# Finer split of the last image's final convolution step, add and store across engines

A Trainium2 kernel in raw Bass, reviewed for correctness before it was run.

## The reference

~~~python
import numpy as np
import jax
import jax.numpy as jnp
def _softmax(x, axis=-1):
    return jax.nn.softmax(x, axis=axis)
def _gelu(x):
    return jax.nn.gelu(x, approximate=True)
def _silu(x):
    return jax.nn.silu(x)
def _sigmoid(x):
    return jax.nn.sigmoid(x)
def _layernorm(x, axis=-1, eps=1e-05):
    m = jnp.mean(x, axis=axis, keepdims=True)
    v = jnp.var(x, axis=axis, keepdims=True)
    return (x - m) / jnp.sqrt(v + eps)
def _scatter_add(tgt, idx, src, axis=0):
    return tgt.at[idx].add(src)
def _segment_sum(src, seg, n):
    return jax.ops.segment_sum(src, seg, n)
kernel_name = 'mk_conv_preact_d1_conv_nchw128_r4_928f8c'
def setup_inputs(seed: int=0):
    np.random.seed(seed)
    _w = jnp.asarray
    def _rec_inputs():
        import jax
        import jax.numpy as jnp
        _gk = jax.random.key(seed)
        x = -7.109e-05 + 0.9999 * jax.random.normal(jax.random.fold_in(_gk, 1), (8, 32, 64, 64), jnp.float32)
        return x
    x = _rec_inputs()
    def _L0_conv_setup():
        import jax, jax.numpy as jnp
        import numpy as np
        B, C, H, W = (8, 32, 64, 64)
        KERNELS = [1, 3, 5]
        def _dwconv(x, w, k):
            return jax.lax.conv_general_dilated(x, w, window_strides=(1, 1), padding=[(k // 2, k // 2), (k // 2, k // 2)], dimension_numbers=('NCHW', 'OIHW', 'NCHW'), feature_group_count=x.shape[1])
        key = jax.random.key(seed)
        ks = jax.random.split(key, 5)
        x = jax.random.normal(ks[0], (B, C, H, W), jnp.float32)
        w1 = jax.random.normal(ks[1], (4 * C, 1, 1, 1), jnp.float32) * 0.2
        w3 = jax.random.normal(ks[2], (4 * C, 1, 3, 3), jnp.float32) * 0.1
        w5 = jax.random.normal(ks[3], (4 * C, 1, 5, 5), jnp.float32) * 0.05
        w_proj = jax.random.normal(ks[4], (4 * C, 12 * C, 1, 1), jnp.float32) * 0.02
        return {'x': x, 'w1': w1, 'w3': w3, 'w5': w5, 'w_proj': w_proj}
    _L0_conv_all = _L0_conv_setup()
    _L0_conv_in = {k: v for k, v in _L0_conv_all.items() if k in ('w1', 'w3', 'w5', 'w_proj')}
    del _L0_conv_all
    return {'x': x, 'L0_conv_w1': _L0_conv_in['w1'], 'L0_conv_w3': _L0_conv_in['w3'], 'L0_conv_w5': _L0_conv_in['w5'], 'L0_conv_w_proj': _L0_conv_in['w_proj']}
def reference(x, L0_conv_w1, L0_conv_w3, L0_conv_w5, L0_conv_w_proj):
    import jax
    import jax.numpy as jnp
    def _L0_conv_ref(x, w1, w3, w5, w_proj):
        import jax, jax.numpy as jnp
        import numpy as np
        B, C, H, W = (8, 32, 64, 64)
        KERNELS = [1, 3, 5]
        def _dwconv(x, w, k):
            return jax.lax.conv_general_dilated(x, w, window_strides=(1, 1), padding=[(k // 2, k // 2), (k // 2, k // 2)], dimension_numbers=('NCHW', 'OIHW', 'NCHW'), feature_group_count=x.shape[1])
        xd = jnp.concatenate([x[:, :, 0::2, 0::2], x[:, :, 0::2, 1::2], x[:, :, 1::2, 0::2], x[:, :, 1::2, 1::2]], axis=1)
        feats = jnp.concatenate([_dwconv(xd, w1, 1), _dwconv(xd, w3, 3), _dwconv(xd, w5, 5)], axis=1)
        y = jnp.einsum('bchw,oc->bohw', feats, w_proj[:, :, 0, 0])
        c = y.shape[1] // 4
        ll, lh, hl, hh = jnp.split(y, 4, axis=1)
        out = jnp.zeros((y.shape[0], c, y.shape[2] * 2, y.shape[3] * 2), y.dtype)
        out = out.at[:, :, 0::2, 0::2].set(ll).at[:, :, 0::2, 1::2].set(lh).at[:, :, 1::2, 0::2].set(hl).at[:, :, 1::2, 1::2].set(hh)
        return out
    def _gn(v, G=32, eps=1e-05):
        B_, C_, H_, W_ = v.shape
        g = v.reshape(B_, G, C_ // G, H_, W_)
        m = jnp.mean(g, axis=(2, 3, 4), keepdims=True)
        s = jnp.var(g, axis=(2, 3, 4), keepdims=True)
        return ((g - m) / jnp.sqrt(s + eps)).reshape(v.shape)
    def _ln_c(v, eps=1e-06):
        m = jnp.mean(v, axis=1, keepdims=True)
        s = jnp.var(v, axis=1, keepdims=True)
        return (v - m) / jnp.sqrt(s + eps)
    def _ln_t(v, eps=1e-05):
        m = jnp.mean(v, axis=-1, keepdims=True)
        s = jnp.var(v, axis=-1, keepdims=True)
        return (v - m) / jnp.sqrt(s + eps)
    def _to_tokens(v):
        B_, C_, H_, W_ = v.shape
        return v.reshape(B_, C_, H_ * W_).transpose(0, 2, 1)
    def _from_tokens(t, like):
        B_, C_, H_, W_ = like.shape
        return t.transpose(0, 2, 1).reshape(B_, C_, H_, W_)
    x = x + _L0_conv_ref(_gn(x), L0_conv_w1, L0_conv_w3, L0_conv_w5, L0_conv_w_proj)
    return x
_drawn_inputs = setup_inputs
def setup_inputs(seed=0):
    import zlib
    import numpy as np
    out = dict(_drawn_inputs(seed))
    spreads = {}
    factors = {}
    for name, (base, spread) in spreads.items():
        noise = np.random.default_rng([zlib.crc32(name.encode()), seed]).standard_normal(out[name].shape)
        drawn = base * np.exp(spread * noise) if base else spread * noise
        out[name] = jnp.asarray(drawn.astype(out[name].dtype))
    for name, factor in factors.items():
        out[name] = (out[name] * factor).astype(out[name].dtype)
    return out
~~~

## The kernel before

This version passed the check below.

~~~python
from contextlib import ExitStack
import concourse.bass as bass
from concourse import mybir
ALU = mybir.AluOpType
ACT = mybir.ActivationFunctionType
F32 = mybir.dt.float32
F32R = mybir.dt.float32r
B, C, H, W = 8, 32, 64, 64
PH, PW = H // 2, W // 2
P = 4 * C
HALF = P // 2
PAIRS = B // 2
EPS = 1e-5
BANK_ROWS = 512 // PW
BANKS = PH // BANK_ROWS
PITCH = PW + 2
G_ROWS = PH + 4
G_SIZE = G_ROWS * PITCH + 4
S_SIZE = PH * PITCH + 4
INNER = [(0, 0)] + [(dy, dx) for dy in (-1, 0, 1) for dx in (-1, 0, 1) if (dy, dx) != (0, 0)]
RING = [(dy, dx) for dy in range(-2, 3) for dx in range(-2, 3) if max(abs(dy), abs(dx)) == 2]
EXTRA = [(1, 2), (-1, 2), (1, -2)]
EXTRA_OF = {0: EXTRA}
POOL_TAPS = [(0, 2), (-2, -2), (-2, 2), (2, -2), (2, 2), (-2, -1), (2, 1)]
POOL_N = [5, 5, 5, 6, 6, 6, 6, 6]
POOL_OF = [POOL_TAPS[:n] for n in POOL_N]
DVE_FIRST = (0, -2)
DVE_OF = [[DVE_FIRST] + [t for t in RING if t not in POOL_OF[b] + EXTRA_OF.get(b, []) + [DVE_FIRST]]
          for b in range(B)]
PE_TAPS = INNER + EXTRA
N_INNER, N_PE = len(INNER), len(PE_TAPS)
N_PROD = [len(taps) - 1 for taps in POOL_OF]
PROD_SIZE = max((PH - abs(dy)) * (PW - abs(dx)) for taps in POOL_OF for dy, dx in taps[1:])
LATE = (0, 1)
ADD_X_AT = [(4, 2), (6, 2), (7, 4)]
N_PADS = 7
PRODS = 10
TOP = BANK_ROWS + 1
WARM = (2, 2)
SUMS = 3
SLOTS = 4
def products_before(b):
    return sum(N_PROD[:b])
def steps_before(b):
    return sum(len(DVE_OF[n]) - 1 for n in range(b))
def w5_col(tap):
    return (tap[0] + 2) * 5 + tap[1] + 2
W3_AT, W1_AT = 25, 34
N_COEF = 35
def w3_col(tap):
    return W3_AT + (tap[0] + 1) * 3 + tap[1] + 1
def span(d, lo, hi):
    return max(lo, -d), min(hi, PH - d)
def build(nc, x, w1, w3, w5, wp, out):
    with ExitStack() as ctx:
        def sb(name, shape, dt):
            return ctx.enter_context(nc.sbuf_tensor(name, shape, dt))
        def ps(name, shape):
            return ctx.enter_context(nc.psum_tensor(name, shape, F32))
        def sem(name):
            return ctx.enter_context(nc.semaphore(name))
        X = sb("X", [P, PAIRS, PH, W], F32)
        Y = sb("Y", [P, 2, PH, PW, 2], F32)
        G = sb("G", [P, SLOTS, G_SIZE], F32)
        HI = sb("HI", [P, SLOTS, S_SIZE], F32R)
        LO = sb("LO", [P, SLOTS, S_SIZE], F32R)
        RING_SUM = sb("RING_SUM", [P, SUMS, PH, PW], F32)
        PROD = sb("PROD", [P, PRODS, PROD_SIZE], F32)
        F = sb("F", [P, 2, PH * PW], F32)
        wp_sb = sb("wp_sb", [P, 3 * P], F32)
        w_sb = sb("w_sb", [P, N_COEF], F32)
        coef = sb("coef", [P, N_COEF], F32)
        wpT = sb("wpT", [P, 3, P], F32)
        weff = sb("weff", [P, N_PE, P], F32)
        whi = sb("whi", [P, N_PE, P], F32R)
        wlo = sb("wlo", [P, N_PE, P], F32R)
        ident = sb("ident", [P, P], F32)
        ident_ph = sb("ident_ph", [P, P], F32)
        wp_ph = sb("wp_ph", [P, 3, P], F32)
        avg = sb("avg", [P, P], F32)
        mhalf = sb("mhalf", [P, PAIRS], F32)
        st = sb("st", [P, PAIRS, 4, 6], F32)
        agg = sb("agg", [P, PAIRS, 2], F32)
        dev = sb("dev", [P, PAIRS], F32)
        dev2 = sb("dev2", [P, PAIRS], F32)
        vare = sb("vare", [P, PAIRS], F32)
        rstd = sb("rstd", [P, PAIRS], F32)
        nbias = sb("nbias", [P, PAIRS], F32)
        YP = ps("YP", [P, 2, PH * PW])
        ACC = ps("ACC", [P, PH, PW])
        WT_PS = ps("WT_PS", [P, 512])
        SMALL = ps("SMALL", [P, 512])
        COEF_PS = SMALL[:, 0:N_COEF]
        COMB = [bank[:, 40:40 + 2 * PAIRS].rearrange("p (t s) -> p t s", s=2) for bank in (SMALL, SMALL, WT_PS, WT_PS)]
        x_loaded = [sem(f"x_loaded{t}") for t in range(PAIRS)]
        x_top = sem("x_top")
        wp_loaded, w_loaded = sem("wp_loaded"), sem("w_loaded")
        const_step, pads_zero = sem("const_step"), sem("pads_zero")
        permuted, g_top, hi_top = sem("permuted"), sem("g_top"), sem("hi_top")
        wt_ready, coef_ready = sem("wt_ready"), sem("coef_ready")
        wpT_ready, coef_copied = sem("wpT_ready"), sem("coef_copied")
        w5_scaled, weff_step = sem("w5_scaled"), sem("weff_step")
        whi_ready, wlo_ready, extra_ready = sem("whi_ready"), sem("wlo_ready"), sem("extra_ready")
        extra_low_ready = sem("extra_low_ready")
        bn_done, agg_done, comb_done = sem("bn_done"), sem("agg_done"), sem("comb_done")
        stat_step, rstd_done, stats_ready = sem("stat_step"), sem("rstd_done"), sem("stats_ready")
        stat_step_in = sem("stat_step_in")
        g_ready, hi_ready = sem("g_ready"), sem("hi_ready")
        neg_ready = sem("neg_ready")
        lo_ready = [sem(f"lo_ready{b}") for b in range(B)]
        first_prod, prod_ready, prod_added = sem("first_prod"), sem("prod_ready"), sem("prod_added")
        acc_step, late_done, f_ready = sem("acc_step"), sem("late_done"), sem("f_ready")
        last_bank = sem("last_bank")
        inner_done, conv_done, y_copied = sem("inner_done"), sem("conv_done"), sem("y_copied")
        half_added, last_added, stored = sem("half_added"), sem("last_added"), sem("stored")
        row_added = [sem(f"row_added{t}") for t in range(PAIRS - 1)]
        def image(tile, b, at, rows):
            size = rows * PITCH
            return tile[:, b % SLOTS, at:at + size].rearrange("p (r c) -> p r c", c=PITCH)
        def g_image(b, r0=0, r1=PH):
            return image(G, b, (2 + r0) * PITCH, r1 - r0)[:, :, 2:PITCH]
        def g_tap(b, tap, full=False):
            dy, dx = tap
            v = image(G, b, (2 + dy) * PITCH + 2 + dx, PH)[:, :, 0:PW]
            (r0, r1), (c0, c1) = ((0, PH), (0, PW)) if full else (span(dy, 0, PH), span(dx, 0, PW))
            return v[:, r0:r1, c0:c1]
        def part(tile, tap):
            (r0, r1), (c0, c1) = span(tap[0], 0, PH), span(tap[1], 0, PW)
            return tile[:, r0:r1, c0:c1]
        def prod(b, k):
            (r0, r1), (c0, c1) = span(POOL_OF[b][k + 1][0], 0, PH), span(POOL_OF[b][k + 1][1], 0, PW)
            return PROD[:, (products_before(b) + k) % PRODS, 0:(r1 - r0) * (c1 - c0)].rearrange("p (r c) -> p r c", c=c1 - c0)
        def s_image(tile, b, r0=0, r1=PH):
            return image(tile, b, r0 * PITCH, r1 - r0)[:, :, 2:PITCH]
        def of5(tap):
            return coef[:, w5_col(tap):w5_col(tap) + 1]
        block = ctx.enter_context(nc.Block())
        def load_x(eng, t, s, r0, r1):
            for par in range(2):
                for i in range(2):
                    p0 = HALF * par + C * i
                    src = x[2 * t + par].rearrange("c (h i) w -> i c h w", i=2)[i]
                    eng.dma_start(X[p0:p0 + C, t, r0:r1, :], src[:, r0:r1, :]).then_inc(s, 16)
        @block.sync
        def _(sp):
            load_x(sp, 0, x_top, 0, PH // 2)
            load_x(sp, 0, x_loaded[0], PH // 2, PH)
            for t in range(1, PAIRS):
                load_x(sp, t, x_loaded[t], 0, PH)
            def store(b, r0, r1):
                t, par = b // 2, b % 2
                for i in range(2):
                    p0 = HALF * par + C * i
                    dst = out[b].rearrange("c (h i) w -> i c h w", i=2)[i]
                    sp.dma_start(dst[:, r0:r1, :], X[p0:p0 + C, t, r0:r1, :]).then_inc(stored, 16)
            for t in range(PAIRS - 1):
                sp.wait_ge(row_added[t], 16)
                store(2 * t, 0, PH)
                store(2 * t + 1, 0, PH)
            for half in range(2):
                sp.wait_ge(half_added, half + 1)
                store(B - 2, half * BANK_ROWS, (half + 1) * BANK_ROWS)
            for half in range(2):
                sp.wait_ge(last_added, 2 * half + 2)
                store(B - 1, half * BANK_ROWS, (half + 1) * BANK_ROWS)
            sp.wait_ge(stored, 16 * (2 * B + 4))
        @block.gpsimd
        def _(pool):
            pool.memset(ident[:, :], 0.0).then_inc(const_step, 1)
            pool.memset(avg[:, :], 0.0).then_inc(const_step, 1)
            pool.wait_ge(const_step, 2)
            pool.affine_select(out=ident[:, :], in_=ident[:, :], compare_op=ALU.not_equal, fill=1.0,
                               base=0, pattern=[[-1, P]], channel_multiplier=1).then_inc(const_step, 1)
            pool.affine_select(out=avg[:, :], in_=avg[:, :], compare_op=ALU.not_equal, fill=0.5,
                               base=0, pattern=[[-1, P]], channel_multiplier=1).then_inc(const_step, 1)
            a = avg[:, :].rearrange("p (b i c) -> p b i c", b=2, i=2)
            for i in range(2):
                pool.wait_ge(const_step, 4 + i)
                pool.affine_select(out=a[:, :, i, :], in_=a[:, :, i, :], compare_op=ALU.not_equal, fill=0.5,
                                   base=-C * (1 - i), pattern=[[-HALF, 2], [-1, C]],
                                   channel_multiplier=1).then_inc(const_step, 1)
            pool.memset(mhalf[:, :], -0.5).then_inc(const_step, 1)
            for tile in (HI, LO):
                v = tile[:, :, 0:PH * PITCH].rearrange("p b (r c) -> p b r c", c=PITCH)
                pool.memset(v[:, :, :, 0:2].bitcast(F32), 0.0).then_inc(pads_zero, 1)
                pool.memset(tile[:, :, PH * PITCH:S_SIZE].bitcast(F32), 0.0).then_inc(pads_zero, 1)
            v = G[:, :, 0:G_ROWS * PITCH].rearrange("p b (r c) -> p b r c", c=PITCH)
            pool.memset(v[:, :, 2:PH + 2, 0:2], 0.0).then_inc(pads_zero, 1)
            pool.memset(G[:, :, 0:2 * PITCH], 0.0).then_inc(pads_zero, 1)
            pool.memset(G[:, :, (PH + 2) * PITCH:G_SIZE], 0.0).then_inc(pads_zero, 1)
            def inv_std(n, a, b):
                pool.wait_ge(const_step, 7)
                pool.wait_ge(stat_step, n)
                pool.tensor_tensor(rstd[:, a:b], vare[:, a:b], mhalf[:, a:b], ALU.pow).then_inc(rstd_done, 1)
            def sum_ring(b):
                pool.wait_ge(hi_ready, b + 1)
                if b == 0:
                    pool.tensor_tensor(s_image(LO, b), g_image(b), s_image(HI, b).bitcast(F32),
                                       ALU.subtract).then_inc(lo_ready[0], 1)
                else:
                    pool.wait_ge(pads_zero, N_PADS)
                    pool.wait_ge(neg_ready, b)
                    at, size = 2 * PITCH + 2, PH * PITCH - 2
                    pool.dma_start(LO[:, b % SLOTS, 2:2 + size], G[:, b % SLOTS, at:at + size],
                                   accum_op=ALU.add).then_inc(lo_ready[b], 16)
                pool.wait_ge(first_prod, b + 1)
                for k in range(N_PROD[b]):
                    pool.wait_ge(prod_ready, products_before(b) + k + 1)
                    if k > 0:
                        pool.wait_ge(prod_added, products_before(b) + k)
                    dst = part(RING_SUM[:, b % SUMS, :, :], POOL_OF[b][k + 1])
                    pool.tensor_tensor(dst, dst, prod(b, k), ALU.add).then_inc(prod_added, 1)
                    if (b, k) in ADD_X_AT:
                        add_x(ADD_X_AT.index((b, k)))
            def add_x(t):
                pool.wait_ge(y_copied, 4 * (t + 1))
                pool.dma_start(X[:, t, :, :].rearrange("p h w -> p (h w)"),
                               Y[:, t % 2, :, :, :].rearrange("p h w j -> p (h w j)"),
                               accum_op=ALU.add).then_inc(row_added[t], 16)
            inv_std(1, 0, 1)
            pool.wait_ge(extra_ready, 1)
            pool.tensor_tensor(wlo[:, N_INNER:N_PE, :], weff[:, N_INNER:N_PE, :],
                               whi[:, N_INNER:N_PE, :].bitcast(F32), ALU.subtract).then_inc(extra_low_ready, 1)
            pool.wait_ge(whi_ready, 1)
            pool.tensor_tensor(wlo[:, 0:N_INNER, :], weff[:, 0:N_INNER, :],
                               whi[:, 0:N_INNER, :].bitcast(F32), ALU.subtract).then_inc(wlo_ready, 1)
            sum_ring(0)
            inv_std(2, 1, 2)
            for b in range(1, B):
                sum_ring(b)
                if b == 1:
                    inv_std(3, 2, PAIRS)
            pool.wait_ge(y_copied, 2 * (B - 1))
            for half in range(2):
                rows = slice(half * BANK_ROWS, (half + 1) * BANK_ROWS)
                xr = X[0:HALF, PAIRS - 1, rows, :].rearrange("p h w -> p (h w)")
                yr = Y[0:HALF, (PAIRS - 1) % 2, rows, :, :].rearrange("p h w j -> p (h w j)")
                pool.tensor_tensor(xr, xr, yr, ALU.add).then_inc(half_added, 1)
        @block.scalar
        def _(act):
            act.dma_start(wp_sb[:, :], wp.rearrange("o c a b -> o (c a b)")).then_inc(wp_loaded, 16)
            act.dma_start(w_sb[:, 0:W3_AT], w5.rearrange("c a h w -> c (a h w)")).then_inc(w_loaded, 16)
            act.dma_start(w_sb[:, W3_AT:W1_AT], w3.rearrange("c a h w -> c (a h w)")).then_inc(w_loaded, 16)
            act.dma_start(w_sb[:, W1_AT:N_COEF], w1.rearrange("c a h w -> c (a h w)")).then_inc(w_loaded, 16)
            act.wait_ge(wt_ready, 1)
            for k in range(3):
                act.activation(wpT[:, k, :].rearrange("p (j i o) -> p j i o", j=2, i=2),
                               WT_PS[:, k * P:(k + 1) * P].rearrange("p (i j o) -> p j i o", j=2, i=2),
                               ACT.Copy).then_inc(wpT_ready, 1)
            act.wait_ge(wpT_ready, 3)
            act.wait_ge(coef_copied, 1)
            def scale_w5(n0, n1):
                for n in range(n0, n1):
                    act.activation(weff[:, n, :], wpT[:, 2, :], ACT.Copy,
                                   scale=of5(PE_TAPS[n])).then_inc(w5_scaled, 1)
            scale_w5(0, N_PE)
            act.wait_ge(w5_scaled, N_PE)
            act.activation(whi[:, N_INNER:N_PE, :], weff[:, N_INNER:N_PE, :], ACT.Copy).then_inc(extra_ready, 1)
            def normalise(b, r0, r1, done):
                if b >= SLOTS:
                    act.wait_ge(f_ready, b - SLOTS + 1)
                    act.wait_ge(lo_ready[b - SLOTS], 16 if b > SLOTS else 1)
                t, p0 = b // 2, HALF * (b % 2)
                rows = X[p0:p0 + HALF, t, r0:r1, :].rearrange("p h (w j) -> p h w j", j=2)
                for j in range(2):
                    act.activation(g_image(b, r0, r1)[HALF * j:HALF * (j + 1)], rows[:, :, :, j], ACT.Identity,
                                   bias=nbias[p0:p0 + HALF, t:t + 1],
                                   scale=rstd[p0:p0 + HALF, t:t + 1]).then_inc(done, 1)
            def split(b):
                act.wait_ge(g_ready, 2 * b + 2)
                if b >= SLOTS:
                    act.wait_ge(inner_done, b - SLOTS + 1)
                act.activation(s_image(HI, b), g_image(b), ACT.Copy).then_inc(hi_ready, 1)
                act.wait_ge(hi_ready, b + 1)
                act.activation(s_image(LO, b), s_image(HI, b).bitcast(F32), ACT.Copy,
                               scale=-1.0).then_inc(neg_ready, 1)
            def products(b):
                if b - SUMS in LATE:
                    act.wait_ge(f_ready, b - SUMS + 1)
                elif b > SUMS:
                    act.wait_ge(acc_step, steps_before(b - SUMS) + 1)
                act.activation(RING_SUM[:, b % SUMS, :, :], g_tap(b, POOL_OF[b][0], True), ACT.Copy,
                               scale=of5(POOL_OF[b][0])).then_inc(first_prod, 1)
                for k in range(N_PROD[b]):
                    if products_before(b) + k >= PRODS:
                        act.wait_ge(prod_added, products_before(b) + k - PRODS + 1)
                    act.activation(prod(b, k), g_tap(b, POOL_OF[b][k + 1]), ACT.Copy,
                                   scale=of5(POOL_OF[b][k + 1])).then_inc(prod_ready, 1)
            def copy_y(b):
                act.wait_ge(conv_done, b + 1)
                if b >= 4:
                    act.wait_ge(row_added[b // 2 - 2], 16)
                p0 = HALF * (b % 2)
                for j in range(2):
                    act.activation(Y[p0:p0 + HALF, b // 2 % 2, :, :, j],
                                   YP[HALF * j:HALF * (j + 1), b % 2, :].rearrange("p (h w) -> p h w", w=PW),
                                   ACT.Copy).then_inc(y_copied, 1)
            act.wait_ge(pads_zero, N_PADS)
            act.wait_ge(stats_ready, 1)
            normalise(0, 0, TOP, g_top)
            act.wait_ge(g_top, 2)
            act.activation(s_image(HI, 0, 0, TOP), g_image(0, 0, TOP), ACT.Copy).then_inc(hi_top, 1)
            normalise(0, TOP, PH, g_ready)
            act.wait_ge(g_ready, 2)
            act.activation(s_image(HI, 0, TOP, PH), g_image(0, TOP, PH), ACT.Copy).then_inc(hi_ready, 1)
            products(0)
            for b in range(1, B):
                if b >= 3:
                    copy_y(b - 3)
                if b in (2, 4):
                    act.wait_ge(stats_ready, b // 2 + 1)
                normalise(b, 0, PH, g_ready)
                split(b)
                products(b)
            copy_y(B - 3)
            copy_y(B - 2)
        @block.vector
        def _(dve):
            def permute(dst, src):
                dve.tensor_copy(dst.rearrange("p (j i c) -> p j i c", j=2, i=2),
                                src.rearrange("p (i j c) -> p j i c", i=2, j=2)).then_inc(permuted, 1)
            dve.wait_ge(const_step, 4)
            permute(ident_ph[:, :], ident[:, :])
            dve.wait_ge(wp_loaded, 16)
            for k in range(3):
                permute(wp_ph[:, k, :], wp_sb[:, k * P:(k + 1) * P])
            dve.wait_ge(coef_ready, 1)
            dve.tensor_copy(coef[:, :], COEF_PS).then_inc(coef_copied, 1)
            def bn(t, q0=0, q1=4):
                for q in range(q0, q1):
                    if t == 0 and q == 0:
                        dve.wait_ge(x_top, 64)
                    elif t == 0 and q == 2 or q == 0:
                        dve.wait_ge(x_loaded[t], 64)
                    rows = X[:, t, q * PH // 4:(q + 1) * PH // 4, :].rearrange("p h w -> p (h w)")
                    dve.bn_stats(st[:, t, q, :], rows).then_inc(bn_done, 1)
            def aggregate(t):
                dve.wait_ge(bn_done, 4 * t + 4)
                dve.bn_aggr(agg[:, t, :], st[:, t, :, :].rearrange("p q s -> p (q s)")).then_inc(agg_done, 1)
            def variance(n, a, b):
                dve.wait_ge(comb_done, n)
                dve.tensor_tensor(dev[:, a:b], agg[:, a:b, 0], COMB[a][:, a:b, 0], ALU.subtract).then_inc(stat_step_in, 1)
                dve.wait_ge(stat_step_in, 2 * n - 1)
                dve.tensor_tensor(dev2[:, a:b], dev[:, a:b], dev[:, a:b], ALU.mult).then_inc(stat_step_in, 1)
                dve.wait_ge(stat_step_in, 2 * n)
                dve.scalar_tensor_tensor(vare[:, a:b], dev2[:, a:b], EPS, COMB[a][:, a:b, 1],
                                         ALU.add, ALU.add).then_inc(stat_step, 1)
            def bias(n, a, b):
                dve.wait_ge(rstd_done, n)
                dve.scalar_tensor_tensor(nbias[:, a:b], COMB[a][:, a:b, 0], -1.0, rstd[:, a:b],
                                         ALU.mult, ALU.mult).then_inc(stats_ready, 1)
            def add_w3(*taps):
                for n in taps:
                    dve.wait_ge(w5_scaled, n + 1)
                    dve.scalar_tensor_tensor(weff[:, n, :], wpT[:, 1, :], coef[:, w3_col(INNER[n]):w3_col(INNER[n]) + 1],
                                             weff[:, n, :], ALU.mult, ALU.add).then_inc(weff_step, 1)
            dve.wait_ge(wpT_ready, 3)
            dve.wait_ge(coef_copied, 1)
            bn(0, 0, 2)
            add_w3(0, 1, 2)
            bn(0, 2, 4)
            aggregate(0)
            add_w3(3, 4)
            variance(1, 0, 1)
            add_w3(5, 6)
            bias(1, 0, 1)
            add_w3(7, 8)
            dve.scalar_tensor_tensor(weff[:, 0, :], wpT[:, 0, :], coef[:, W1_AT:W1_AT + 1],
                                     weff[:, 0, :], ALU.mult, ALU.add).then_inc(weff_step, 1)
            dve.wait_ge(weff_step, N_INNER + 1)
            dve.tensor_copy(whi[:, 0:N_INNER, :], weff[:, 0:N_INNER, :]).then_inc(whi_ready, 1)
            bn(1)
            def add_tap(b, k):
                tap, last = DVE_OF[b][k], len(DVE_OF[b]) - 1
                steps, f_image = steps_before(b), F[:, b % 2, :].rearrange("p (h w) -> p h w", w=PW)
                if k > 0:
                    dve.wait_ge(acc_step, steps + k)
                if k == 0 and b in LATE:
                    if b > 0:
                        dve.wait_ge(f_ready, b)
                    dve.wait_ge(g_ready, 2 * b + 2)
                    dve.tensor_scalar(ACC[:, :, :], g_tap(b, tap, True), of5(tap), None,
                                      ALU.mult).then_inc(acc_step, 1)
                elif k == 0:
                    dve.wait_ge(f_ready, b)
                    dve.wait_ge(prod_added, products_before(b + 1))
                    dve.scalar_tensor_tensor(ACC[:, :, :], g_tap(b, tap, True), of5(tap), RING_SUM[:, b % SUMS, :, :],
                                             ALU.mult, ALU.add).then_inc(acc_step, 1)
                elif k < last:
                    dve.scalar_tensor_tensor(part(ACC, tap), g_tap(b, tap), of5(tap), part(ACC, tap),
                                             ALU.mult, ALU.add).then_inc(acc_step, 1)
                elif b in LATE:
                    dve.scalar_tensor_tensor(part(ACC, tap), g_tap(b, tap), of5(tap), part(ACC, tap),
                                             ALU.mult, ALU.add).then_inc(late_done, 1)
                    dve.wait_ge(late_done, LATE.index(b) + 1)
                    if b >= 2:
                        dve.wait_ge(conv_done, b - 1)
                    dve.wait_ge(prod_added, products_before(b + 1))
                    dve.tensor_tensor(f_image, ACC[:, :, :], RING_SUM[:, b % SUMS, :, :], ALU.add).then_inc(f_ready, 1)
                else:
                    if b >= 2:
                        dve.wait_ge(conv_done, b - 1)
                    dve.scalar_tensor_tensor(f_image, g_tap(b, tap, True), of5(tap), ACC[:, :, :],
                                             ALU.mult, ALU.add).then_inc(f_ready, 1)
            between = {(0, 0): lambda: aggregate(1), (0, 2): lambda: (bn(2), aggregate(2)), (0, 3): lambda: variance(2, 1, 2),
                       (0, 4): lambda: bn(3), (0, 6): lambda: aggregate(3), (0, 5): lambda: bias(2, 1, 2),
                       (0, 7): lambda: variance(3, 2, PAIRS), (1, 5): lambda: bias(3, 2, PAIRS)}
            for b in range(B):
                for k in range(len(DVE_OF[b])):
                    add_tap(b, k)
                    if (b, k) in between:
                        between[b, k]()
            for half in range(2):
                dve.wait_ge(last_bank, half + 1)
                r0 = half * BANK_ROWS
                for j in range(2):
                    xr = X[HALF:P, PAIRS - 1, r0:r0 + BANK_ROWS, :].rearrange("p h (w j) -> p h w j", j=2)[:, :, :, j]
                    yr = YP[HALF * j:HALF * (j + 1), 1, r0 * PW:(r0 + BANK_ROWS) * PW].rearrange("p (h w) -> p h w", w=PW)
                    dve.tensor_tensor(xr, yr, xr, ALU.add).then_inc(last_added, 1)
        @block.tensor
        def _(pe):
            pe.wait_ge(const_step, 4)
            for k in range(3):
                pe.wait_ge(permuted, k + 2)
                mm = nc.tensor.transpose(WT_PS[:, k * P:(k + 1) * P], wp_ph[:, k, :], ident[:, :])
            mm.then_inc(wt_ready, 1)
            pe.wait_ge(w_loaded, 48)
            nc.tensor.matmul(COEF_PS, ident_ph[:, :], w_sb[:, :],
                             start=True, stop=True).then_inc(coef_ready, 1)
            def combine(n, a, b):
                pe.wait_ge(const_step, 6)
                pe.wait_ge(agg_done, b)
                nc.tensor.matmul(COMB[a][:, a:b, :].rearrange("p t s -> p (t s)"), avg[:, :],
                                 agg[:, a:b, :].rearrange("p t s -> p (t s)"),
                                 start=True, stop=True).then_inc(comb_done, 1)
            def tap_matmuls(b, n, w, tile, start=False, banks=range(BANKS)):
                dy, dx = PE_TAPS[n]
                c0, c1 = (0, PW) if abs(dx) < 2 else span(dx, 0, PW)
                for bank in banks:
                    r0, r1 = span(dy, bank * BANK_ROWS, (bank + 1) * BANK_ROWS)
                    src = image(tile, b, (r0 + dy) * PITCH + 2 + dx, r1 - r0)[:, :, c0:c1]
                    dst = YP[:, b % 2, r0 * PW:r1 * PW].rearrange("p (r c) -> p r c", c=PW)[:, :, c0:c1]
                    mm = nc.tensor.matmul(dst, w[:, n, :], src, start=start, stop=False, skip_group_check=True)
                return mm
            def high(b):
                if b == 0:
                    for bank, rows_ready in enumerate([hi_top, hi_ready]):
                        pe.wait_ge(rows_ready, 1)
                        for n in range(N_INNER):
                            tap_matmuls(b, n, whi, HI, start=(n == 0), banks=[bank])
                    combine(2, 1, 2)
                    pe.wait_ge(wlo_ready, 1)
                else:
                    pe.wait_ge(hi_ready, b + 1)
                    if b >= 2:
                        pe.wait_ge(y_copied, 2 * (b - 1))
                    for n in range(N_INNER):
                        tap_matmuls(b, n, whi, HI, start=(n == 0))
                if b == 1:
                    combine(3, 2, PAIRS)
                for n in range(N_INNER):
                    tap_matmuls(b, n, wlo, HI)
            def low(b):
                pe.wait_ge(lo_ready[b], 16 if b > 0 else 1)
                for n in range(N_INNER):
                    mm = tap_matmuls(b, n, whi, LO)
                extra = EXTRA_OF.get(b, [])
                if extra:
                    pe.wait_ge(extra_low_ready, 1)
                for tap in extra:
                    n = PE_TAPS.index(tap)
                    tap_matmuls(b, n, whi, HI)
                    tap_matmuls(b, n, wlo, HI)
                    mm = tap_matmuls(b, n, whi, LO)
                mm.then_inc(inner_done, 1)
            def ring(b):
                pe.wait_ge(f_ready, b + 1)
                for bank in range(BANKS):
                    cols = slice(bank * 512, (bank + 1) * 512)
                    mm = nc.tensor.matmul(YP[:, b % 2, cols], wpT[:, 2, :], F[:, b % 2, cols],
                                          start=False, stop=True, skip_group_check=True)
                    if b == B - 1:
                        mm.then_inc(last_bank, 1)
                if b < B - 1:
                    mm.then_inc(conv_done, 1)
            def keep_warm():
                nc.tensor.matmul(YP[:, 0, 0:3 * P], ident[:, :], wp_ph[:, :, :].rearrange("p k o -> p (k o)"),
                                 start=True, stop=True)
            for _ in range(WARM[0]):
                keep_warm()
            combine(1, 0, 1)
            for _ in range(WARM[1]):
                keep_warm()
            pe.wait_ge(whi_ready, 1)
            for b in range(B):
                high(b)
                if b > 0:
                    ring(b - 1)
                low(b)
            ring(B - 1)
_INS = ["x", "L0_conv_w1", "L0_conv_w3", "L0_conv_w5", "L0_conv_w_proj"]
def kernel(**inputs):
    import numpy as _np
    import concourse.bacc as _bacc
    from concourse import mybir as _mybir
    from concourse.bass_utils import run_bass_kernel_spmd as _run
    nc = _bacc.Bacc("TRN2", target_bir_lowering=False, num_devices=1)
    arrays, args = {}, []
    for name in _INS:
        a = _np.ascontiguousarray(inputs[name])
        arrays[f"in_{name}_dram"] = a
        args.append(nc.dram_tensor(f"in_{name}_dram", a.shape, _mybir.dt.from_np(a.dtype), kind="ExternalInput").ap())
    args.append(nc.dram_tensor("out_dram", (B, C, H, W), F32, kind="ExternalOutput").ap())
    build(nc, *args)
    r = _run(nc, [arrays], core_ids=[0])
    return r.results[0]["out_dram"]
~~~

## The change

The change shortens the kernel's tail. The last image's output is finished in three row blocks (16, 8 and 8 rows) instead of two halves, so the vector add and the store of one block overlap the tensor work of the next. Three low-part taps of the second bank are held back until after the first bank's ring matmul, so the first block is released sooner. The stores of the last two blocks are shared between the sync and scalar DMA queues.

~~~diff
--- before.py
+++ after.py
@@ -38,8 +38,10 @@
 TOP = BANK_ROWS + 1
 WARM = (2, 2)
 SUMS = 3
 SLOTS = 4
+LAST_ROWS = [(0, BANK_ROWS), (BANK_ROWS, 3 * BANK_ROWS // 2), (3 * BANK_ROWS // 2, PH)]
+HELD = 3
 def products_before(b):
     return sum(N_PROD[:b])
 def steps_before(b):
     return sum(len(DVE_OF[n]) - 1 for n in range(b))
@@ -109,9 +111,9 @@
         neg_ready = sem("neg_ready")
         lo_ready = [sem(f"lo_ready{b}") for b in range(B)]
         first_prod, prod_ready, prod_added = sem("first_prod"), sem("prod_ready"), sem("prod_added")
         acc_step, late_done, f_ready = sem("acc_step"), sem("late_done"), sem("f_ready")
-        last_bank = sem("last_bank")
+        last_rows = sem("last_rows")
         inner_done, conv_done, y_copied = sem("inner_done"), sem("conv_done"), sem("y_copied")
         half_added, last_added, stored = sem("half_added"), sem("last_added"), sem("stored")
         row_added = [sem(f"row_added{t}") for t in range(PAIRS - 1)]
         def image(tile, b, at, rows):
@@ -140,31 +142,33 @@
                 for i in range(2):
                     p0 = HALF * par + C * i
                     src = x[2 * t + par].rearrange("c (h i) w -> i c h w", i=2)[i]
                     eng.dma_start(X[p0:p0 + C, t, r0:r1, :], src[:, r0:r1, :]).then_inc(s, 16)
+        def store_rows(eng, b, i, r0, r1):
+            p0 = HALF * (b % 2) + C * i
+            dst = out[b].rearrange("c (h i) w -> i c h w", i=2)[i]
+            eng.dma_start(dst[:, r0:r1, :], X[p0:p0 + C, b // 2, r0:r1, :]).then_inc(stored, 16)
         @block.sync
         def _(sp):
             load_x(sp, 0, x_top, 0, PH // 2)
             load_x(sp, 0, x_loaded[0], PH // 2, PH)
             for t in range(1, PAIRS):
                 load_x(sp, t, x_loaded[t], 0, PH)
             def store(b, r0, r1):
-                t, par = b // 2, b % 2
                 for i in range(2):
-                    p0 = HALF * par + C * i
-                    dst = out[b].rearrange("c (h i) w -> i c h w", i=2)[i]
-                    sp.dma_start(dst[:, r0:r1, :], X[p0:p0 + C, t, r0:r1, :]).then_inc(stored, 16)
+                    store_rows(sp, b, i, r0, r1)
             for t in range(PAIRS - 1):
                 sp.wait_ge(row_added[t], 16)
                 store(2 * t, 0, PH)
                 store(2 * t + 1, 0, PH)
             for half in range(2):
                 sp.wait_ge(half_added, half + 1)
                 store(B - 2, half * BANK_ROWS, (half + 1) * BANK_ROWS)
-            for half in range(2):
-                sp.wait_ge(last_added, 2 * half + 2)
-                store(B - 1, half * BANK_ROWS, (half + 1) * BANK_ROWS)
-            sp.wait_ge(stored, 16 * (2 * B + 4))
+            for n, (r0, r1) in enumerate(LAST_ROWS):
+                sp.wait_ge(last_added, 2 * n + 2)
+                for i in range(2 if n == 0 else 1):
+                    store_rows(sp, B - 1, i, r0, r1)
+            sp.wait_ge(stored, 16 * (2 * B + 6))
         @block.gpsimd
         def _(pool):
             pool.memset(ident[:, :], 0.0).then_inc(const_step, 1)
             pool.memset(avg[:, :], 0.0).then_inc(const_step, 1)
@@ -313,8 +317,11 @@
                 split(b)
                 products(b)
             copy_y(B - 3)
             copy_y(B - 2)
+            for n, (r0, r1) in enumerate(LAST_ROWS[1:]):
+                act.wait_ge(last_added, 2 * n + 4)
+                store_rows(act, B - 1, 1, r0, r1)
         @block.vector
         def _(dve):
             def permute(dst, src):
                 dve.tensor_copy(dst.rearrange("p (j i c) -> p j i c", j=2, i=2),
@@ -409,14 +416,13 @@
                 for k in range(len(DVE_OF[b])):
                     add_tap(b, k)
                     if (b, k) in between:
                         between[b, k]()
-            for half in range(2):
-                dve.wait_ge(last_bank, half + 1)
-                r0 = half * BANK_ROWS
+            for n, (r0, r1) in enumerate(LAST_ROWS):
+                dve.wait_ge(last_rows, n + 1)
                 for j in range(2):
-                    xr = X[HALF:P, PAIRS - 1, r0:r0 + BANK_ROWS, :].rearrange("p h (w j) -> p h w j", j=2)[:, :, :, j]
-                    yr = YP[HALF * j:HALF * (j + 1), 1, r0 * PW:(r0 + BANK_ROWS) * PW].rearrange("p (h w) -> p h w", w=PW)
+                    xr = X[HALF:P, PAIRS - 1, r0:r1, :].rearrange("p h (w j) -> p h w j", j=2)[:, :, :, j]
+                    yr = YP[HALF * j:HALF * (j + 1), 1, r0 * PW:r1 * PW].rearrange("p (h w) -> p h w", w=PW)
                     dve.tensor_tensor(xr, yr, xr, ALU.add).then_inc(last_added, 1)
         @block.tensor
         def _(pe):
             pe.wait_ge(const_step, 4)
@@ -461,10 +467,11 @@
                 for n in range(N_INNER):
                     tap_matmuls(b, n, wlo, HI)
             def low(b):
                 pe.wait_ge(lo_ready[b], 16 if b > 0 else 1)
+                held = HELD if b == B - 1 else 0
                 for n in range(N_INNER):
-                    mm = tap_matmuls(b, n, whi, LO)
+                    mm = tap_matmuls(b, n, whi, LO, banks=range(BANKS) if n < N_INNER - held else [0])
                 extra = EXTRA_OF.get(b, [])
                 if extra:
                     pe.wait_ge(extra_low_ready, 1)
                 for tap in extra:
@@ -474,16 +481,22 @@
                     mm = tap_matmuls(b, n, whi, LO)
                 mm.then_inc(inner_done, 1)
             def ring(b):
                 pe.wait_ge(f_ready, b + 1)
+                if b == B - 1:
+                    for n, (r0, r1) in enumerate(LAST_ROWS):
+                        if n == 1:
+                            for tap in range(N_INNER - HELD, N_INNER):
+                                tap_matmuls(b, tap, whi, LO, banks=[1])
+                        cols = slice(r0 * PW, r1 * PW)
+                        nc.tensor.matmul(YP[:, b % 2, cols], wpT[:, 2, :], F[:, b % 2, cols],
+                                         start=False, stop=True, skip_group_check=True).then_inc(last_rows, 1)
+                    return
                 for bank in range(BANKS):
                     cols = slice(bank * 512, (bank + 1) * 512)
                     mm = nc.tensor.matmul(YP[:, b % 2, cols], wpT[:, 2, :], F[:, b % 2, cols],
                                           start=False, stop=True, skip_group_check=True)
-                    if b == B - 1:
-                        mm.then_inc(last_bank, 1)
-                if b < B - 1:
-                    mm.then_inc(conv_done, 1)
+                mm.then_inc(conv_done, 1)
             def keep_warm():
                 nc.tensor.matmul(YP[:, 0, 0:3 * P], ident[:, :], wp_ph[:, :, :].rearrange("p k o -> p (k o)"),
                                  start=True, stop=True)
             for _ in range(WARM[0]):
~~~

## The check

The check is the build for the chip, then a run in the instruction-level simulator with its race detector on. The run must end, and the outputs must be finite and agree with the reference within bounds. The ways it can end:

A. it passes
B. a data race: two accesses to the same memory (SBUF, PSUM or DRAM) that nothing orders, a PSUM bank conflict among them
C. a semaphore race: a wait that different increments can meet, or an increment or clear that is not ordered with a wait and can change what the wait sees
D. deadlock or hang: instructions wait on each other for ever, whether the build finds the cycle, the simulator stops, or the run times out
E. NaN or inf turns up in an output or on the way
F. wrong values: finite, but they differ from the reference by more than the check allows
G. a read of memory that was never written or still holds another tile's data, or an access out of bounds
H. the build refuses the kernel: no space, an operand or instruction that the hardware rules do not allow, or a check of the builder such as low-precision accumulation
I. the chip stops the program with an error

## The review, before the run

**Constants.** `BANK_ROWS` is 16 and `LAST_ROWS` is (0,16), (16,24), (24,32). In columns of `YP[:, 1, :]` these are 0:512, 512:768 and 768:1024. `YP` holds 4 KiB per image, which is two 2 KiB banks. The first block is one whole bank. The second and third blocks share the other bank.

**PSUM, last image (least trusted).**
- In `ring(7)`, PE issues the block 0 matmul, the three held taps on bank 1, the block 1 matmul, then the block 2 matmul. Each block matmul carries `.then_inc(last_rows, 1)`.
- DVE does `dve.wait_ge(last_rows, n + 1)` and then reads `YP[HALF * j:HALF * (j + 1), 1, r0 * PW:r1 * PW]`.
- For n = 0, DVE reads the first bank while PE writes the second. This is safe, as in the old code.
- For n = 1, the wait is met at `last_rows` = 2, when block 1's matmul is done. PE does not wait before block 2, which writes columns 768:1024 on all 128 partitions.
- DVE meanwhile reads columns 512:768 of the same bank, on partitions 0–63 for j = 0 and 64–127 for j = 1. Columns differ, but bank and quadrants are the same.
- No semaphore runs from DVE back to PE here, and none makes DVE's n = 1 read wait for `last_rows` = 3.
- The Trainium skill's PSUM page says a TensorE write and a VectorE read in one bank and quadrant collide even on disjoint columns, and that guarding must be by bank rather than by address.
- DVE may still be busy with block 0's two 512-element adds when block 1 finishes. That affects only how often the two overlap; it is not an order.
- The old loop released whole banks through `last_bank`, so it had no such pair.

**Held taps.**
- `low(7)` sends taps 6–8 to bank 0 only. `ring(7)` sends the same three to `banks=[1]` before either bank 1 ring matmul. Every tap lands exactly once per bank.
- `start=True` was issued in `high(7)`, and all later matmuls accumulate. The second `stop=True` in the bank is harmless to the data, and `skip_group_check=True` is set.
- `LO` slot 3 is not rewritten after image 7.
- `inner_done` now rises before the held taps. Its largest wait is `b - SLOTS + 1` = 4, so nobody depends on its eighth increment.
- `EXTRA_OF` has no entry for 7, so `mm` is the last tap's matmul on bank 0.

**Counts.**
- `last_rows`: 3 increments; waits 1, 2, 3.
- `last_added`: 6 increments, all from DVE; SP waits 2, 4, 6 and ACT waits 4, 6.
- `stored`: 12 stores for pairs 0–2, 4 for image 6, 4 from SP and 2 from ACT for image 7. That is 22 = 2·8 + 6. The only wait is for the full total, so two queues feeding it is unambiguous.
- `conv_done`: still images 0–6 only, because `ring(7)` returns early.

**SBUF and DRAM.**
- DVE writes `X[64:128, 3, r0:r1]`. SP stores partitions 64–95 and ACT 96–127 of the later blocks, each after both j adds. Destinations are disjoint.
- Pool's final add uses partitions 0–63 only.
- `F[:, 1]` is complete at `f_ready` 8.

**Deadlock.** ACT's new waits come after its last `copy_y`, and DVE's tail needs nothing from ACT after that point. No cycle exists.

**Shapes and numerics.** Block matmuls of 256 columns fit a bank, and the 8-row views match on `X` and `YP`. The held taps only change the order of fp32 accumulation. Every element read was written earlier.

**Remaining doubt.** The pair is disjoint by bytes, so a detector that compares only addresses would stay silent and the values would be right. With bank conflicts counted, the unordered n = 1 read against the n = 2 matmul is reported.

Chances: A 0.25, B 0.67, C 0.02, D 0.01, E 0.005, F 0.015, G 0.005, H 0.015, I 0.01.

Forecast: B

## The result

The version failed with a data race.

~~~text
PsumBankConflict: PSUM bank conflict (core 0): DVE READ(YP) and the earlier PE WRITE(YP) both use PSUM bank 3, partitions 0-31, and nothing orders them: the earlier instruction is PE instruction #478 and engine DVE is only synchronized with PE instructions through #477. Two engines may not access one 2048-byte PSUM bank within the same 32-partition quadrant at the same time, reads included and whether or not their bytes overlap (here partitions 0-127 on PE and 0-63 on DVE): the bank is one single-ported RAM per partition and the hardware does not arbitrate. On trn2 the NEFF runs to completion and NRT reports TRAINIUM_NC_ERROR_TYPE_PSUM_COLLISION (NRT_EXEC_COMPLETED_WITH_ERR, code 1004), a colliding read can return corrupted data and a colliding Activation or DVE write is mostly dropped; measured for every pairing of a PE write, an Activation read or write and a DVE read or write in one block, clean across quadrants and across banks. Order the two with a semaphore wait, or put them on different banks. (neuron-cc's scheduler fences such pairs, in a pass concourse does not run; Tile serializes the accesses to each PSUM bank.)
Prior Instruction I-1286 :  PE Matmult out=[dt.float32@YP_set+1792:[[2048, 128], [1, 256]]] in=[dt.float32@F_set+1792:[[2048, 128], [1, 256]], dt.float32@wpT_set+256:[[384, 128], [1, 128]]] start_tensor_calc=False stop_tensor_calc=True tile_size=(128, 128) tile_position=(0, 0)  update:S[last_rows]++1
Current Instruction I-757 : DVE TensorTensor wait:S[last_rows]>=2 out=[dt.float32@X_set+531456:[[8192, 64], [2, 256]]] in=[dt.float32@YP_set+1536:[[2048, 64], [1, 256]], dt.float32@X_set+531456:[[8192, 64], [2, 256]]] op=AluOpType.add  update:S[last_added]++1
~~~

## The repair

A later version passed the same check. Against the failing version:

~~~diff
--- before.py
+++ after.py
@@ -39,7 +39,7 @@
 WARM = (2, 2)
 SUMS = 3
 SLOTS = 4
-LAST_ROWS = [(0, BANK_ROWS), (BANK_ROWS, 3 * BANK_ROWS // 2), (3 * BANK_ROWS // 2, PH)]
+LAST_ROWS = [(0, BANK_ROWS), (BANK_ROWS, PH)]
 HELD = 3
 def products_before(b):
     return sum(N_PROD[:b])
@@ -167,7 +167,7 @@
                 sp.wait_ge(last_added, 2 * n + 2)
                 for i in range(2 if n == 0 else 1):
                     store_rows(sp, B - 1, i, r0, r1)
-            sp.wait_ge(stored, 16 * (2 * B + 6))
+            sp.wait_ge(stored, 16 * (2 * B + 4))
         @block.gpsimd
         def _(pool):
             pool.memset(ident[:, :], 0.0).then_inc(const_step, 1)
~~~

## Which parts matter

Each of these was run through the same check:

- only the part of the repair at lines 42 to 42 (from `LAST_ROWS = [(0, BANK_ROWS), (BANK_ROWS, 3 * BANK_ROWS // 2), (3 * BAN`) of the failing version: deadlocked ("DeadlockException: Deadlock detected! / simulate(): machine quiescent with 5 timeline(s) still parked — deadlock: /   core 0 I-1279: parked on SemWait { wait: SyncWait { sync_type: semaphore, id: 152, ant_name: Some("stored"), wait_mode: sem_ge_imm, wait_value: Some(352), wait_reg: None }, receive_overhead_ns: 0 }")
- only the part of the repair at lines 170 to 170 (from `sp.wait_ge(stored, 16 * (2 * B + 6))`) of the failing version: failed with a data race, as before

## Why

**The fault.** `LAST_ROWS` divides the last image into (0, 16), (16, 24) and (24, 32) rows. A row is 32 fp32 columns, so the blocks cover columns 0:512, 512:768 and 768:1024 of `YP[:, 1, :]`. A PSUM bank holds 512 fp32 columns, so blocks 1 and 2 lie in the same bank.

In `ring(7)`, PE issues the matmuls of blocks 1 and 2 one after the other. Each carries `.then_inc(last_rows, 1)`. DVE runs `dve.wait_ge(last_rows, n + 1)`, so its block 1 add needs only the value 2. Block 1's matmul gives that value. PE does not wait before block 2, so DVE may read columns 512:768 while PE writes columns 768:1024 of that bank.

**The message, worked out.** Image slot 1 of `YP` starts at element 1024.
- The PE write at `YP_set+1792` starts at column 768. It is block 2.
- The DVE read at `YP_set+1536` starts at column 512. It is block 1.
- The `X` offset is 531456 = 64·8192 + 3·2048 + 16·64, which is partition 64, pair 3, row 16, j = 0.
- The DVE instruction shows `wait:S[last_rows]>=2`.

The tool places both in bank 3. DVE is synchronized through PE #477, and the write is PE #478. By code order, #477 is block 1's matmul and #478 is block 2's. The two byte ranges do not overlap, and the message says that this makes no difference. DVE's j = 1 read, on partitions 64–127, has the same missing order. The report names only the j = 0 read.

**The repair.** Line 42 makes `LAST_ROWS` equal to `[(0, BANK_ROWS), (BANK_ROWS, PH)]`. Each block is then one whole bank. `last_rows` reaches 2 only after the last matmul into bank 3, and PE writes nothing after it. Block 0's add may still overlap bank 3's matmuls, but it reads another bank. This orders the accesses, so it is a cure and not only a silenced check. The price is that the finer overlap inside bank 3 is given up.

Line 170 is bookkeeping that the new list makes necessary. Stores are now 12 for pairs 0–2, 4 for image 6 and 4 for image 7. That is 20 = 2·8 + 4, or 320 counts. The runs of the parts agree:
- Line 42 alone deadlocked on `stored` with wait value 352. The 20 stores raise only 320, so SP's final wait can never be met.
- Line 170 alone still failed with the race, since the blocks still shared a bank.

The held taps, the early `inner_done`, the shared `store_rows` helper and the stores on ACT's queue all remain in the version that passed. None of them causes the fault.

**Not settled.** Three blocks could be kept if DVE's block 1 add waited for `last_rows` to reach 3 (not run). The race stopped the check, so no run shows whether the three-block version's output values would have matched.

## On a chip

Yes, it could do harm whenever the two accesses overlap in time. The Trainium skill's "PSUM — Partial Sum Buffer" page reports a TensorE write against a VectorE read in one bank and quadrant raising `PSUM_COLLISION` (status 1004) even on disjoint columns, with colliding reads mostly returning wrong data. Nothing shown measures how often this kernel's timing would bring the two together on a chip.

## The review in hindsight

The review was right on the letter and on the pair. The deciding step was to turn row blocks into columns and then into banks: "The second and third blocks share the other bank." It then asked what separates DVE's n = 1 read from block 2's matmul and found that "PE does not wait before block 2". The tool named these two instructions, with the same wait value of 2.

It left some chance that the detector compares only addresses. The message settles that: bytes need not overlap. A recount of the code also gives its 22 stores. The wait value 352 in the line-42-only run is that total times 16, and that run hung because only 20 stores remained. No real flaw shows in the review.

## What to carry to other kernels

When a change releases PSUM results in smaller pieces, convert each piece to banks and check whether the producer still writes the same bank and quadrant after signalling the consumer. Disjoint columns are not enough for two engines; the signal must follow the last write to that bank and quadrant, or the consumer's read must be ordered before the next such write. When the number of pieces changes, recount every completion total that depends on it: here the piece list without the matching `stored` total deadlocked.
